# A change to a kernel

A Trainium2 kernel in Tile for eight cores. Each change is traced through the code before it is run; then its result is given, and at the end why.

## The inputs

From the reference program:

~~~python
kernel_name = 'mk_flamingo_gated_d1_seqx_r8_65349a'
~~~

The reference program's inputs, by name, type and shape, before any split over the cores:

~~~text
x: bfloat16 [32, 128, 128]
ctx_1024: bfloat16 [32, 128, 128]
mask_BxS2_ff0: bfloat16 [32, 128]
g_xattn: bfloat16 [1]
g_ffn: bfloat16 [1]
L0_xattn_wq: bfloat16 [128, 128]
L0_xattn_bq: bfloat16 [128]
L0_xattn_wk: bfloat16 [128, 128]
L0_xattn_bk: bfloat16 [128]
L0_xattn_wv: bfloat16 [128, 128]
L0_xattn_bv: bfloat16 [128]
L0_xattn_wo: bfloat16 [128, 128]
L0_xattn_bo: bfloat16 [128]
L0_ffn_gate_w: bfloat16 [128, 8]
L0_ffn_w1: bfloat16 [8, 128, 512]
L0_ffn_w3: bfloat16 [8, 128, 512]
L0_ffn_w2: bfloat16 [8, 512, 128]
~~~

## The kernel

This version passes the check below.

~~~python
import numpy as np
import ml_dtypes
import concourse.bass as bass
from concourse import mybir
from concourse.libnrt import PhysicalAddress, get_dma_mask_from_physical, logical_to_physical_core_id
AX = ("core_a", "core_b", "hbm")
BF = mybir.dt.bfloat16
F32 = mybir.dt.float32
U32 = mybir.dt.uint32
ALU = mybir.AluOpType
ACT = mybir.ActivationFunctionType
NB, S, D, H, DK, E, F = 4, 128, 128, 16, 8, 8, 512
NC = F // 128
def input_shard_spec():
    return {"x": (AX, None, None), "ctx_1024": (AX, None, None), "mask_BxS2_ff0": (AX, None)}
def send_mask(src, dst):
    full = get_dma_mask_from_physical(src, dst)
    engines = [i for i in range(16) if full >> i & 1]
    if len(engines) > 8:
        engines = engines[::2]
    return sum(1 << i for i in engines)
def constants():
    i = np.arange(128)
    window = (np.abs(i[:, None] - i[None, :]) <= 32) | (i[:, None] < 16) | (i[None, :] < 16)
    neg = np.where(window, 0.0, -30000.0)
    cb = np.concatenate([np.eye(128), neg], 1).astype(ml_dtypes.bfloat16)
    hm = ((i[:, None] // 8) % 4 == np.arange(4)[None, :]).astype(np.float32)
    io = np.tile(np.arange(8, dtype=np.float32), (128, 1))
    cf = np.concatenate([np.eye(128, dtype=np.float32), hm, io], 1).astype(np.float32)
    return cb, cf
def kernel(tc, ins, outs):
    nc = tc.nc
    out = outs[0]
    ov = out.rearrange("(r b) t d -> b t r d", b=NB)
    cb_np, cf_np = constants()
    cb_d, cf_d = nc.inline_tensor(cb_np, name="const_bf"), nc.inline_tensor(cf_np, name="const_f32")
    V, A, P, T, SP = nc.vector, nc.scalar, nc.gpsimd, nc.tensor, nc.sync
    with (
        tc.sbuf_pool(name="const", bufs=1) as cst,
        tc.sbuf_pool(name="keep", bufs=1) as keep,
        tc.sbuf_pool(name="work", bufs=3) as wk,
        tc.psum_pool(name="big", bufs=5) as pbig,
        tc.psum_pool(name="misc", bufs=3) as pmisc,
    ):
        X = cst.tile([128, NB, D], BF, name="X")
        C = cst.tile([128, NB, D], BF, name="C")
        CB = cst.tile([128, 256], BF, name="CB")
        CF = cst.tile([128, 140], F32, name="CF")
        WQ = cst.tile([128, 128], BF, name="WQ")
        WK = cst.tile([128, 128], BF, name="WK")
        WV = cst.tile([128, 128], BF, name="WV")
        WO = cst.tile([128, 128], BF, name="WO")
        GW = cst.tile([128, 8], BF, name="GW")
        MK = cst.tile([128, NB], BF, name="MK")
        BQ = cst.tile([128, 1], BF, name="BQ")
        BK = cst.tile([128, 1], BF, name="BK")
        BV = cst.tile([128, 1], BF, name="BV")
        BO = cst.tile([1, 128], BF, name="BO")
        GG = cst.tile([128, 2], BF, name="GG")
        W1 = cst.tile([128, E, F], BF, name="W1")
        W3 = cst.tile([128, E, F], BF, name="W3")
        W2 = cst.tile([128, E, NC, D], BF, name="W2")
        SP.dma_start(out=X[:], in_=ins["x"].rearrange("b t d -> t b d"))
        A.dma_start(out=CB[:], in_=cb_d[:])
        A.dma_start(out=C[:], in_=ins["ctx_1024"].rearrange("b t d -> t b d"))
        SP.dma_start(out=WK[:], in_=ins["L0_xattn_wk"][:])
        SP.dma_start(out=WQ[:], in_=ins["L0_xattn_wq"][:])
        P.dma_start(out=BK[:], in_=ins["L0_xattn_bk"][:].unsqueeze(1))
        P.dma_start(out=BQ[:], in_=ins["L0_xattn_bq"][:].unsqueeze(1))
        A.dma_start(out=WV[:], in_=ins["L0_xattn_wv"][:])
        P.dma_start(out=MK[:], in_=ins["mask_BxS2_ff0"].rearrange("b s -> s b"))
        SP.dma_start(out=CF[:], in_=cf_d[:])
        P.dma_start(out=GG[:, 0:1], in_=ins["g_xattn"][:].unsqueeze(0).broadcast_to([128, 1]))
        P.dma_start(out=GG[:, 1:2], in_=ins["g_ffn"][:].unsqueeze(0).broadcast_to([128, 1]))
        SP.dma_start(out=WO[:], in_=ins["L0_xattn_wo"][:])
        P.dma_start(out=BV[:], in_=ins["L0_xattn_bv"][:].unsqueeze(1))
        P.dma_start(out=BO[:], in_=ins["L0_xattn_bo"][:].unsqueeze(0))
        P.dma_start(out=GW[:], in_=ins["L0_ffn_gate_w"][:])
        for lo, hi in ((0, 2), (2, 8)):
            SP.dma_start(out=W1[:, lo:hi], in_=ins["L0_ffn_w1"][lo:hi].rearrange("e d f -> d e f"))
            SP.dma_start(out=W3[:, lo:hi], in_=ins["L0_ffn_w3"][lo:hi].rearrange("e d f -> d e f"))
            SP.dma_start(out=W2[:, lo:hi], in_=ins["L0_ffn_w2"][lo:hi].rearrange("e (p c) d -> p e c d", c=NC))
        IDB, NEG = CB[:, 0:128], CB[:, 128:256]
        IDF, HM, IOT = CF[:, 0:128], CF[:, 128:132], CF[:, 132:140]
        G = [keep.tile([128, 8, D], BF, name=f"G{b}") for b in range(NB)]
        HALF = cst.tile([128, 1], F32, name="HALF")
        P.memset(HALF[:], -0.5)
        ONES = cst.tile([1, 128], BF, name="ONES")
        P.memset(ONES[:], 1.0)
        for b in range(NB):
            P.memset(G[b][:], 0.0)
        TG = cst.tile([128, 2], F32, name="TG")
        EM = cst.tile([128, NB], F32, name="EM")
        A.activation(TG[:], GG[:], ACT.Tanh)
        A.activation(EM[:], MK[:], ACT.Exp)
        TGH = cst.tile([128, 1], F32, name="TGH")
        P.tensor_scalar(TGH[:], TG[:, 1:2], 0.5, None, ALU.mult)
        XT = cst.tile([128, NB, 128], BF, name="XT")
        CT = cst.tile([128, NB, 128], BF, name="CT")
        XN = cst.tile([128, NB, D], BF, name="XN")
        st = cst.tile([128, NB, 6], F32, name="st")
        mv = cst.tile([128, NB, 2], F32, name="mv")
        rs = cst.tile([128, NB], F32, name="rs")
        ct_ps = pmisc.tile([128, NB, 128], BF, name="ct_ps", tag="m")
        for b in range(NB):
            T.transpose(ct_ps[:, b], C[:, b], IDB)
        A.copy(CT[:], ct_ps[:])
        def rstd(dst, var):
            P.tensor_scalar(dst, var, 1e-5, None, ALU.add)
            P.tensor_tensor(dst, dst, HALF[:].broadcast_to(list(dst.shape)), ALU.pow)
        for b in range(NB):
            V.bn_stats(st[:, b], X[:, b])
            V.bn_aggr(mv[:, b], st[:, b])
        for h in range(2):
            rstd(rs[:, 2 * h:2 * h + 2], mv[:, 2 * h:2 * h + 2, 1])
        for h in range(2):
            xt_ps = pmisc.tile([128, 2, 128], BF, name="xt_ps", tag="m")
            for b in (2 * h, 2 * h + 1):
                V.tensor_scalar(XN[:, b], X[:, b], mv[:, b, 0:1], rs[:, b:b + 1], ALU.subtract, ALU.mult)
                T.transpose(xt_ps[:, b - 2 * h], XN[:, b], IDB)
            V.tensor_copy(XT[:, 2 * h:2 * h + 2], xt_ps[:])
        KT = cst.tile([128, NB, 128], BF, name="KT")
        QT = cst.tile([128, NB, 128], BF, name="QT")
        QX = cst.tile([128, NB, 4, 128], BF, name="QX")
        VX = cst.tile([128, NB, H, DK + 1], BF, name="VX")
        k_ps = pbig.tile([128, NB, 128], F32, name="k_ps", tag="b")
        T.matmul(k_ps[:], WK[:], CT[:], start=True, stop=True)
        A.activation(KT[:], k_ps[:], ACT.Identity, bias=BK[:])
        v_ps = pbig.tile([128, NB, 128], F32, name="v_ps", tag="b")
        for b in range(NB):
            T.matmul(v_ps[:, b], CT[:, b], WV[:], start=True, stop=True)
            V.tensor_scalar(VX[:, b, :, 0:DK], v_ps[:, b].rearrange("p (h k) -> p h k", h=H), EM[:, b:b + 1], None, ALU.mult)
        P.tensor_copy(VX[:, :, :, DK], EM[:].unsqueeze(2).broadcast_to([128, NB, H]))
        for h in range(2):
            hb = slice(2 * h, 2 * h + 2)
            q_ps = pbig.tile([128, 2, 128], F32, name="q_ps", tag="b")
            T.matmul(q_ps[:], WQ[:], XT[:, hb], start=True, stop=True)
            A.activation(QT[:, hb], q_ps[:], ACT.Identity, bias=BQ[:])
            for v in range(4):
                V.tensor_scalar(QX[:, hb, v], QT[:, hb], HM[:, v:v + 1], None, ALU.mult)
        X1 = cst.tile([128, NB, D], F32, name="X1")
        BVB = cst.tile([128, 128], BF, name="BVB")
        BR = cst.tile([128, 128], F32, name="BR")
        WOF = cst.tile([128, 128], F32, name="WOF")
        GWF = cst.tile([128, 8], F32, name="GWF")
        P.tensor_copy(WOF[:], WO[:])
        P.tensor_copy(GWF[:], GW[:])
        P.tensor_copy(BVB[:], BV[:].broadcast_to([128, 128]))
        b_ps = pmisc.tile([128, 128], F32, name="b_ps", tag="m")
        T.matmul(b_ps[:], BVB[:], WO[:], start=True, stop=False)
        T.matmul(b_ps[:], ONES[:], BO[:], start=False, stop=True)
        V.tensor_scalar(BR[:], b_ps[:], TG[:, 0:1], None, ALU.mult)
        P.tensor_tensor(X1[:], X[:], BR[:].unsqueeze(1).broadcast_to([128, NB, 128]), ALU.add)
        RD = cst.tile([128, NB, H], F32, name="RD")
        ACC = cst.tile([128, NB, D], F32, name="ACC")
        ACC2 = cst.tile([128, NB, D], F32, name="ACC2")
        NT = cst.tile([128, NB, 128], BF, name="NT")
        GWT = cst.tile([128, NB, E], F32, name="GWT")
        last_exp = None
        for b in range(NB):
            PT = wk.tile([128, 4, 4, 128], BF, name="PT")
            for g in range(4):
                s_ps = pbig.tile([128, 4, 128], F32, name="s_ps", tag="b")
                T.matmul(s_ps[:], IDB, NEG.unsqueeze(1).broadcast_to([128, 4, 128]), start=True, stop=False)
                rows = slice(32 * g, 32 * g + 32)
                T.matmul(s_ps[:], KT[rows, b], QX[rows, b], start=False, stop=True)
                last_exp = A.activation(PT[:, g], s_ps[:], ACT.Exp, scale=float(1.0 / np.sqrt(DK)))
            o_ps = pmisc.tile([128, H, DK + 1], F32, name="o_ps", tag="m")
            for h in range(H):
                T.matmul(o_ps[:, h], PT[:, h // 4, h % 4], VX[:, b, h], start=True, stop=True)
            V.reciprocal(RD[:, b], o_ps[:, :, DK])
            O = wk.tile([128, H, DK], F32, name="O")
            V.tensor_tensor(O[:], o_ps[:, :, 0:DK], RD[:, b].unsqueeze(2).broadcast_to([128, H, DK]), ALU.mult)
            ot_ps = pmisc.tile([128, 128], F32, name="ot_ps", tag="m")
            T.transpose(ot_ps[:], O[:].rearrange("p h k -> p (h k)"), IDF)
            OT = wk.tile([128, 128], F32, name="OT")
            V.tensor_copy(OT[:], ot_ps[:])
            w_ps = pmisc.tile([128, 128], F32, name="w_ps", tag="m")
            T.matmul(w_ps[:], OT[:], WOF[:], start=True, stop=True)
            V.scalar_tensor_tensor(ACC[:, b], w_ps[:], TG[:, 0:1], X1[:, b], ALU.mult, ALU.add)
            st2 = wk.tile([128, 6], F32, name="st2")
            mv2 = wk.tile([128, 2], F32, name="mv2")
            rs2 = wk.tile([128, 1], F32, name="rs2")
            V.bn_stats(st2[:], ACC[:, b])
            V.bn_aggr(mv2[:], st2[:])
            rstd(rs2[:], mv2[:, 1:2])
            N2 = wk.tile([128, 128], F32, name="N2")
            V.tensor_scalar(N2[:], ACC[:, b], mv2[:, 0:1], rs2[:], ALU.subtract, ALU.mult)
            n_ps = pmisc.tile([128, 128], F32, name="n_ps", tag="m")
            T.transpose(n_ps[:], N2[:], IDF)
            V.tensor_copy(NT[:, b], n_ps[:])
            NTF = wk.tile([128, 128], F32, name="NTF")
            A.copy(NTF[:], n_ps[:])
            l_ps = pmisc.tile([128, 8], F32, name="l_ps", tag="m")
            T.matmul(l_ps[:], NTF[:], GWF[:], start=True, stop=True)
            lg = wk.tile([128, 8], F32, name="lg")
            V.tensor_copy(lg[:], l_ps[:])
            top = wk.tile([128, 8], F32, name="top")
            V.max(top[:], lg[:])
            idx = wk.tile([128, 8], U32, name="idx")
            V.max_index(idx[:], top[:], lg[:])
            idf = wk.tile([128, 2], F32, name="idf")
            P.tensor_copy(idf[:], idx[:, 0:2])
            dl = wk.tile([128, 1], F32, name="dl")
            P.tensor_tensor(dl[:], top[:, 0:1], top[:, 1:2], ALU.subtract)
            th = wk.tile([128, 1], F32, name="th")
            A.activation(th[:], dl[:], ACT.Tanh, scale=0.5)
            ww = wk.tile([128, 2], F32, name="ww")
            P.tensor_scalar(ww[:, 0:1], th[:], 1.0, TGH[:], ALU.add, ALU.mult)
            P.tensor_tensor(ww[:, 1:2], TG[:, 1:2], ww[:, 0:1], ALU.subtract)
            g0 = wk.tile([128, 8], F32, name="g0")
            g1 = wk.tile([128, 8], F32, name="g1")
            P.tensor_scalar(g0[:], IOT, idf[:, 0:1], ww[:, 0:1], ALU.is_equal, ALU.mult)
            P.tensor_scalar(g1[:], IOT, idf[:, 1:2], ww[:, 1:2], ALU.is_equal, ALU.mult)
            P.tensor_tensor(GWT[:, b], g0[:], g1[:], ALU.add)
        R = cst.tile([128, NB, D], BF, name="R")
        with tc.collective(replica_groups=[list(range(8))], shared_outs=[g[:] for g in G], sems=NB) as cc:
            for b in range(NB):
                for e in range(E):
                    h1 = pbig.tile([128, NC, 128], F32, name="h1", tag="b")
                    h3 = pbig.tile([128, NC, 128], F32, name="h3", tag="b")
                    w1v = W1[:, e].rearrange("d (p c) -> d c p", c=NC)
                    w3v = W3[:, e].rearrange("d (p c) -> d c p", c=NC)
                    for c in range(NC):
                        T.matmul(h1[:, c], w1v[:, c], NT[:, b], start=True, stop=True)
                    for c in range(NC):
                        T.matmul(h3[:, c], w3v[:, c], NT[:, b], start=True, stop=True)
                    sl = wk.tile([128, NC, 128], BF, name="sl")
                    with tc.issue_after(last_exp.ins):
                        A.activation(sl[:], h1[:], ACT.Silu)
                    hh = wk.tile([128, NC, 128], BF, name="hh")
                    V.tensor_tensor(hh[:], h3[:], sl[:], ALU.mult)
                    y = pmisc.tile([128, 128], F32, name="y", tag="m")
                    for c in range(NC):
                        T.matmul(y[:], hh[:, c], W2[:, e, c], start=(c == 0), stop=(c == NC - 1))
                    if e % 2 == 0:
                        V.scalar_tensor_tensor(ACC[:, b], y[:], GWT[:, b, e:e + 1], ACC[:, b], ALU.mult, ALU.add)
                    else:
                        ya = wk.tile([128, 128], F32, name="ya")
                        dst = ACC2[:, b] if e == 1 else ya[:]
                        A.activation(dst, y[:], ACT.Copy, scale=GWT[:, b, e:e + 1])
                        if e > 1:
                            P.tensor_tensor(ACC2[:, b], ACC2[:, b], ya[:], ALU.add)
                V.tensor_tensor(R[:, b], ACC[:, b], ACC2[:, b], ALU.add)
                for arm in tc.SwitchCoreId([mybir.EngineType.Pool]):
                    rank = arm.logical % 8
                    if rank == 0:
                        cc.wait_entry_barrier(synchronizes=[G[b][:]])
                        P.tensor_copy(G[b][:, 0, :], R[:, b])
                        cc.wait_inc(cc.sems[b], 7 * 8, acquire=[G[b][:]])
                    else:
                        root = logical_to_physical_core_id(arm.logical - rank, arm.node_id_4, trn_type="TRN2")
                        pa = PhysicalAddress.from_phys(root, node_id=arm.node_id_4)
                        cc.remote_dma(G[b][:, rank, :], R[:, b], remote_sem=cc.sems[b], pid=pa.pnc,
                                      routing_id=pa.rid, dma_engine_mask=send_mask(arm.pa.phys, root))
                SP.dma_start(out=ov[b], in_=G[b][:])
~~~

## The check

Each version is built for the chip and then run in the instruction-level simulator with its race detector on. The run must end, and the outputs must be finite and agree with the reference within bounds. A version can fail by a data race, a semaphore race, a deadlock, NaN or inf, wrong values, a read of memory that it has not written, or a refusal by the build. The simulator fills memory that was never written with NaN and refuses most reads of bytes that still belong to an earlier tile. Tile gives a tile its slot at its first write; tiles of one tag take their slots in the order in which the code first writes them, while other ready work may be reordered; a deadlock over slots is found when the kernel is built. The race detector takes semaphore waits and drains, with what follows from them, as order. Queue order serves between TensorE's matmuls and transposes, except in the row-tile case below; on another engine it does not order a compute instruction's write after an earlier compute instruction's read, whatever the distance. It also counts as data races, when nothing orders them, two engines on one PSUM bank and 32-partition quadrant, reads included; two matmuls from different row tiles of one tiling mode into one bank and quadrant; and two Pool instructions in which different Q7 cores both read or both write the same 16 partitions, the cores being counted from each operand's start partition. A wait on an engine's compute instruction covers its earlier compute instructions. Most reads of SBUF or PSUM bytes last written under another tensor's name are refused, padding included.

## Change 1, to the kernel above

~~~diff
--- before.py
+++ after.py
@@ -22,8 +22,8 @@
 def constants():
     i = np.arange(128)
     window = (np.abs(i[:, None] - i[None, :]) <= 32) | (i[:, None] < 16) | (i[None, :] < 16)
-    neg = np.where(window, 0.0, -30000.0)
-    cb = np.concatenate([np.eye(128), neg], 1).astype(ml_dtypes.bfloat16)
+    keep = window.astype(np.float32)
+    cb = np.concatenate([np.eye(128), keep], 1).astype(ml_dtypes.bfloat16)
     hm = ((i[:, None] // 8) % 4 == np.arange(4)[None, :]).astype(np.float32)
     io = np.tile(np.arange(8, dtype=np.float32), (128, 1))
     cf = np.concatenate([np.eye(128, dtype=np.float32), hm, io], 1).astype(np.float32)
@@ -37,182 +37,169 @@
     V, A, P, T, SP = nc.vector, nc.scalar, nc.gpsimd, nc.tensor, nc.sync
     with (
         tc.sbuf_pool(name="const", bufs=1) as cst,
-        tc.sbuf_pool(name="keep", bufs=1) as keep,
         tc.sbuf_pool(name="work", bufs=3) as wk,
         tc.psum_pool(name="big", bufs=5) as pbig,
         tc.psum_pool(name="misc", bufs=3) as pmisc,
     ):
-        X = cst.tile([128, NB, D], BF, name="X")
-        C = cst.tile([128, NB, D], BF, name="C")
-        CB = cst.tile([128, 256], BF, name="CB")
-        CF = cst.tile([128, 140], F32, name="CF")
-        WQ = cst.tile([128, 128], BF, name="WQ")
-        WK = cst.tile([128, 128], BF, name="WK")
-        WV = cst.tile([128, 128], BF, name="WV")
-        WO = cst.tile([128, 128], BF, name="WO")
-        GW = cst.tile([128, 8], BF, name="GW")
-        MK = cst.tile([128, NB], BF, name="MK")
-        BQ = cst.tile([128, 1], BF, name="BQ")
-        BK = cst.tile([128, 1], BF, name="BK")
-        BV = cst.tile([128, 1], BF, name="BV")
-        BO = cst.tile([1, 128], BF, name="BO")
-        GG = cst.tile([128, 2], BF, name="GG")
-        W1 = cst.tile([128, E, F], BF, name="W1")
-        W3 = cst.tile([128, E, F], BF, name="W3")
-        W2 = cst.tile([128, E, NC, D], BF, name="W2")
-        SP.dma_start(out=X[:], in_=ins["x"].rearrange("b t d -> t b d"))
-        A.dma_start(out=CB[:], in_=cb_d[:])
+        def sb(shape, dt, name):
+            return cst.tile(shape, dt, name=name)
+        X = [sb([128, 2, D], BF, f"X{h}") for h in range(2)]
+        C = sb([128, NB, D], BF, "C")
+        CB, CF = sb([128, 256], BF, "CB"), sb([128, 140], F32, "CF")
+        WQ, WK, WV, WO = (sb([128, 128], BF, n) for n in ("WQ", "WK", "WV", "WO"))
+        GW, MK = sb([128, 8], BF, "GW"), sb([128, NB], BF, "MK")
+        BQ, BK, BV = (sb([128, 1], BF, n) for n in ("BQ", "BK", "BV"))
+        BO, GG = sb([1, 128], BF, "BO"), sb([128, 2], BF, "GG")
+        W1, W3 = sb([128, E, F], BF, "W1"), sb([128, E, F], BF, "W3")
+        W2 = sb([128, E, NC, D], BF, "W2")
+        xv = ins["x"].rearrange("b t d -> t b d")
+        SP.dma_start(out=X[0][:], in_=xv[:, 0:2])
         A.dma_start(out=C[:], in_=ins["ctx_1024"].rearrange("b t d -> t b d"))
-        SP.dma_start(out=WK[:], in_=ins["L0_xattn_wk"][:])
+        SP.dma_start(out=CB[:], in_=cb_d[:])
+        A.dma_start(out=WK[:], in_=ins["L0_xattn_wk"][:])
+        P.dma_start(out=BK[:], in_=ins["L0_xattn_bk"][:].unsqueeze(1))
+        SP.dma_start(out=X[1][:], in_=xv[:, 2:4])
+        A.dma_start(out=WV[:], in_=ins["L0_xattn_wv"][:])
         SP.dma_start(out=WQ[:], in_=ins["L0_xattn_wq"][:])
-        P.dma_start(out=BK[:], in_=ins["L0_xattn_bk"][:].unsqueeze(1))
-        P.dma_start(out=BQ[:], in_=ins["L0_xattn_bq"][:].unsqueeze(1))
-        A.dma_start(out=WV[:], in_=ins["L0_xattn_wv"][:])
         P.dma_start(out=MK[:], in_=ins["mask_BxS2_ff0"].rearrange("b s -> s b"))
+        SP.dma_start(out=BQ[:], in_=ins["L0_xattn_bq"][:].unsqueeze(1))
         SP.dma_start(out=CF[:], in_=cf_d[:])
         P.dma_start(out=GG[:, 0:1], in_=ins["g_xattn"][:].unsqueeze(0).broadcast_to([128, 1]))
         P.dma_start(out=GG[:, 1:2], in_=ins["g_ffn"][:].unsqueeze(0).broadcast_to([128, 1]))
         SP.dma_start(out=WO[:], in_=ins["L0_xattn_wo"][:])
-        P.dma_start(out=BV[:], in_=ins["L0_xattn_bv"][:].unsqueeze(1))
-        P.dma_start(out=BO[:], in_=ins["L0_xattn_bo"][:].unsqueeze(0))
-        P.dma_start(out=GW[:], in_=ins["L0_ffn_gate_w"][:])
+        SP.dma_start(out=BV[:], in_=ins["L0_xattn_bv"][:].unsqueeze(1))
+        SP.dma_start(out=BO[:], in_=ins["L0_xattn_bo"][:].unsqueeze(0))
+        SP.dma_start(out=GW[:], in_=ins["L0_ffn_gate_w"][:])
         for lo, hi in ((0, 2), (2, 8)):
             SP.dma_start(out=W1[:, lo:hi], in_=ins["L0_ffn_w1"][lo:hi].rearrange("e d f -> d e f"))
             SP.dma_start(out=W3[:, lo:hi], in_=ins["L0_ffn_w3"][lo:hi].rearrange("e d f -> d e f"))
             SP.dma_start(out=W2[:, lo:hi], in_=ins["L0_ffn_w2"][lo:hi].rearrange("e (p c) d -> p e c d", c=NC))
-        IDB, NEG = CB[:, 0:128], CB[:, 128:256]
+        IDB, WM = CB[:, 0:128], CB[:, 128:256]
         IDF, HM, IOT = CF[:, 0:128], CF[:, 128:132], CF[:, 132:140]
-        G = [keep.tile([128, 8, D], BF, name=f"G{b}") for b in range(NB)]
-        HALF = cst.tile([128, 1], F32, name="HALF")
-        P.memset(HALF[:], -0.5)
-        ONES = cst.tile([1, 128], BF, name="ONES")
-        P.memset(ONES[:], 1.0)
-        for b in range(NB):
-            P.memset(G[b][:], 0.0)
-        TG = cst.tile([128, 2], F32, name="TG")
-        EM = cst.tile([128, NB], F32, name="EM")
-        A.activation(TG[:], GG[:], ACT.Tanh)
-        A.activation(EM[:], MK[:], ACT.Exp)
-        TGH = cst.tile([128, 1], F32, name="TGH")
-        P.tensor_scalar(TGH[:], TG[:, 1:2], 0.5, None, ALU.mult)
-        XT = cst.tile([128, NB, 128], BF, name="XT")
-        CT = cst.tile([128, NB, 128], BF, name="CT")
-        XN = cst.tile([128, NB, D], BF, name="XN")
-        st = cst.tile([128, NB, 6], F32, name="st")
-        mv = cst.tile([128, NB, 2], F32, name="mv")
-        rs = cst.tile([128, NB], F32, name="rs")
+        HALF, ONES, warm = sb([128, 2], F32, "HALF"), sb([1, 128], BF, "ONES"), sb([128, 2], F32, "warm")
+        V.memset(HALF[:], -0.5)
+        V.memset(ONES[:], 1.0)
+        A.activation(warm[:], HALF[:], ACT.Exp)
+        CT, XT = sb([128, NB, 128], BF, "CT"), sb([128, NB, 128], BF, "XT")
+        KT, QT = sb([128, NB, 128], BF, "KT"), sb([128, NB, 128], BF, "QT")
+        QX, VX = sb([128, NB, 4, 128], BF, "QX"), sb([128, NB, H, DK + 1], BF, "VX")
+        XN = sb([128, NB, D], BF, "XN")
+        st, mv, rs = sb([128, NB, 6], F32, "st"), sb([128, NB, 2], F32, "mv"), sb([128, NB], F32, "rs")
+        TG, EM, TGH = sb([128, 2], F32, "TG"), sb([128, NB], F32, "EM"), sb([128, 1], F32, "TGH")
+        def rstd(dst, var):
+            P.tensor_scalar(dst, var, 1e-5, None, ALU.add)
+            P.tensor_tensor(dst, dst, HALF[:, 0:dst.shape[1]], ALU.pow)
+        for h in range(2):
+            for b in (2 * h, 2 * h + 1):
+                V.bn_stats(st[:, b], X[h][:, b - 2 * h])
+                V.bn_aggr(mv[:, b], st[:, b])
+            rstd(rs[:, 2 * h:2 * h + 2], mv[:, 2 * h:2 * h + 2, 1])
         ct_ps = pmisc.tile([128, NB, 128], BF, name="ct_ps", tag="m")
         for b in range(NB):
             T.transpose(ct_ps[:, b], C[:, b], IDB)
         A.copy(CT[:], ct_ps[:])
-        def rstd(dst, var):
-            P.tensor_scalar(dst, var, 1e-5, None, ALU.add)
-            P.tensor_tensor(dst, dst, HALF[:].broadcast_to(list(dst.shape)), ALU.pow)
-        for b in range(NB):
-            V.bn_stats(st[:, b], X[:, b])
-            V.bn_aggr(mv[:, b], st[:, b])
-        for h in range(2):
-            rstd(rs[:, 2 * h:2 * h + 2], mv[:, 2 * h:2 * h + 2, 1])
-        for h in range(2):
-            xt_ps = pmisc.tile([128, 2, 128], BF, name="xt_ps", tag="m")
-            for b in (2 * h, 2 * h + 1):
-                V.tensor_scalar(XN[:, b], X[:, b], mv[:, b, 0:1], rs[:, b:b + 1], ALU.subtract, ALU.mult)
-                T.transpose(xt_ps[:, b - 2 * h], XN[:, b], IDB)
-            V.tensor_copy(XT[:, 2 * h:2 * h + 2], xt_ps[:])
-        KT = cst.tile([128, NB, 128], BF, name="KT")
-        QT = cst.tile([128, NB, 128], BF, name="QT")
-        QX = cst.tile([128, NB, 4, 128], BF, name="QX")
-        VX = cst.tile([128, NB, H, DK + 1], BF, name="VX")
         k_ps = pbig.tile([128, NB, 128], F32, name="k_ps", tag="b")
         T.matmul(k_ps[:], WK[:], CT[:], start=True, stop=True)
         A.activation(KT[:], k_ps[:], ACT.Identity, bias=BK[:])
-        v_ps = pbig.tile([128, NB, 128], F32, name="v_ps", tag="b")
-        for b in range(NB):
-            T.matmul(v_ps[:, b], CT[:, b], WV[:], start=True, stop=True)
-            V.tensor_scalar(VX[:, b, :, 0:DK], v_ps[:, b].rearrange("p (h k) -> p h k", h=H), EM[:, b:b + 1], None, ALU.mult)
-        P.tensor_copy(VX[:, :, :, DK], EM[:].unsqueeze(2).broadcast_to([128, NB, H]))
         for h in range(2):
             hb = slice(2 * h, 2 * h + 2)
+            xt_ps = pmisc.tile([128, 2, 128], BF, name="xt_ps", tag="m")
+            for b in (2 * h, 2 * h + 1):
+                V.tensor_scalar(XN[:, b], X[h][:, b - 2 * h], mv[:, b, 0:1], rs[:, b:b + 1], ALU.subtract, ALU.mult)
+                T.transpose(xt_ps[:, b - 2 * h], XN[:, b], IDB)
+            V.tensor_copy(XT[:, hb], xt_ps[:])
             q_ps = pbig.tile([128, 2, 128], F32, name="q_ps", tag="b")
             T.matmul(q_ps[:], WQ[:], XT[:, hb], start=True, stop=True)
             A.activation(QT[:, hb], q_ps[:], ACT.Identity, bias=BQ[:])
             for v in range(4):
                 V.tensor_scalar(QX[:, hb, v], QT[:, hb], HM[:, v:v + 1], None, ALU.mult)
-        X1 = cst.tile([128, NB, D], F32, name="X1")
-        BVB = cst.tile([128, 128], BF, name="BVB")
-        BR = cst.tile([128, 128], F32, name="BR")
-        WOF = cst.tile([128, 128], F32, name="WOF")
-        GWF = cst.tile([128, 8], F32, name="GWF")
-        P.tensor_copy(WOF[:], WO[:])
-        P.tensor_copy(GWF[:], GW[:])
-        P.tensor_copy(BVB[:], BV[:].broadcast_to([128, 128]))
-        b_ps = pmisc.tile([128, 128], F32, name="b_ps", tag="m")
-        T.matmul(b_ps[:], BVB[:], WO[:], start=True, stop=False)
-        T.matmul(b_ps[:], ONES[:], BO[:], start=False, stop=True)
-        V.tensor_scalar(BR[:], b_ps[:], TG[:, 0:1], None, ALU.mult)
-        P.tensor_tensor(X1[:], X[:], BR[:].unsqueeze(1).broadcast_to([128, NB, 128]), ALU.add)
-        RD = cst.tile([128, NB, H], F32, name="RD")
-        ACC = cst.tile([128, NB, D], F32, name="ACC")
-        ACC2 = cst.tile([128, NB, D], F32, name="ACC2")
-        NT = cst.tile([128, NB, 128], BF, name="NT")
-        GWT = cst.tile([128, NB, E], F32, name="GWT")
+        A.activation(EM[:], MK[:], ACT.Exp)
+        v_ps = pbig.tile([128, NB, 128], F32, name="v_ps", tag="b")
+        for b in range(NB):
+            T.matmul(v_ps[:, b], CT[:, b], WV[:], start=True, stop=True)
+        for b in range(NB):
+            V.tensor_scalar(VX[:, b, :, 0:DK], v_ps[:, b].rearrange("p (h k) -> p h k", h=H), EM[:, b:b + 1], None, ALU.mult)
+        P.tensor_copy(VX[:, :, :, DK], EM[:].unsqueeze(2).broadcast_to([128, NB, H]))
+        X1, BVB = sb([128, NB, D], F32, "X1"), sb([128, 128], BF, "BVB")
+        BR, WOF, GWF = sb([128, 128], F32, "BR"), sb([128, 128], F32, "WOF"), sb([128, 8], F32, "GWF")
+        def residual():
+            A.activation(TG[:], GG[:], ACT.Tanh)
+            P.tensor_scalar(TGH[:], TG[:, 1:2], 0.5, None, ALU.mult)
+            P.tensor_copy(BVB[:], BV[:].broadcast_to([128, 128]))
+            P.tensor_copy(WOF[:], WO[:])
+            P.tensor_copy(GWF[:], GW[:])
+            b_ps = pmisc.tile([128, 128], F32, name="b_ps", tag="m")
+            T.matmul(b_ps[:], BVB[:], WO[:], start=True, stop=False)
+            T.matmul(b_ps[:], ONES[:], BO[:], start=False, stop=True)
+            V.tensor_scalar(BR[:], b_ps[:], TG[:, 0:1], None, ALU.mult)
+            for h in range(2):
+                P.tensor_tensor(X1[:, 2 * h:2 * h + 2], X[h][:], BR[:].unsqueeze(1).broadcast_to([128, 2, 128]), ALU.add)
+        RD = sb([128, NB, H], F32, "RD")
+        ACC, ACC2 = sb([128, NB, D], F32, "ACC"), sb([128, NB, D], F32, "ACC2")
+        NT, GWT = sb([128, NB, 128], BF, "NT"), sb([128, NB, E], F32, "GWT")
+        PT = {}
         last_exp = None
-        for b in range(NB):
-            PT = wk.tile([128, 4, 4, 128], BF, name="PT")
+        def scores(b):
+            nonlocal last_exp
+            PT[b] = wk.tile([128, 4, 4, 128], BF, name="PT")
             for g in range(4):
                 s_ps = pbig.tile([128, 4, 128], F32, name="s_ps", tag="b")
-                T.matmul(s_ps[:], IDB, NEG.unsqueeze(1).broadcast_to([128, 4, 128]), start=True, stop=False)
                 rows = slice(32 * g, 32 * g + 32)
-                T.matmul(s_ps[:], KT[rows, b], QX[rows, b], start=False, stop=True)
-                last_exp = A.activation(PT[:, g], s_ps[:], ACT.Exp, scale=float(1.0 / np.sqrt(DK)))
-            o_ps = pmisc.tile([128, H, DK + 1], F32, name="o_ps", tag="m")
+                T.matmul(s_ps[:], KT[rows, b], QX[rows, b], start=True, stop=True)
+                last_exp = A.activation(PT[b][:, g], s_ps[:], ACT.Exp, scale=float(1.0 / np.sqrt(DK)))
+                V.tensor_tensor(PT[b][:, g], PT[b][:, g], WM.unsqueeze(1).broadcast_to([128, 4, 128]), ALU.mult)
+        def attend(b):
+            fp = pmisc.tile([128, 512], F32, name="fp", tag="m")
+            o_ps = fp[:, 0:144].rearrange("p (h k) -> p h k", h=H)
+            ot_ps, w_ps, n_ps, l_ps = fp[:, 144:272], fp[:, 272:400], fp[:, 0:128], fp[:, 400:408]
             for h in range(H):
-                T.matmul(o_ps[:, h], PT[:, h // 4, h % 4], VX[:, b, h], start=True, stop=True)
+                T.matmul(o_ps[:, h], PT[b][:, h // 4, h % 4], VX[:, b, h], start=True, stop=True)
             V.reciprocal(RD[:, b], o_ps[:, :, DK])
             O = wk.tile([128, H, DK], F32, name="O")
             V.tensor_tensor(O[:], o_ps[:, :, 0:DK], RD[:, b].unsqueeze(2).broadcast_to([128, H, DK]), ALU.mult)
-            ot_ps = pmisc.tile([128, 128], F32, name="ot_ps", tag="m")
-            T.transpose(ot_ps[:], O[:].rearrange("p h k -> p (h k)"), IDF)
+            T.transpose(ot_ps, O[:].rearrange("p h k -> p (h k)"), IDF)
             OT = wk.tile([128, 128], F32, name="OT")
-            V.tensor_copy(OT[:], ot_ps[:])
-            w_ps = pmisc.tile([128, 128], F32, name="w_ps", tag="m")
-            T.matmul(w_ps[:], OT[:], WOF[:], start=True, stop=True)
-            V.scalar_tensor_tensor(ACC[:, b], w_ps[:], TG[:, 0:1], X1[:, b], ALU.mult, ALU.add)
-            st2 = wk.tile([128, 6], F32, name="st2")
-            mv2 = wk.tile([128, 2], F32, name="mv2")
-            rs2 = wk.tile([128, 1], F32, name="rs2")
+            V.tensor_copy(OT[:], ot_ps)
+            T.matmul(w_ps, OT[:], WOF[:], start=True, stop=True)
+            V.scalar_tensor_tensor(ACC[:, b], w_ps, TG[:, 0:1], X1[:, b], ALU.mult, ALU.add)
+            st2, mv2, rs2 = (wk.tile([128, n], F32, name=f"ln{n}") for n in (6, 2, 1))
             V.bn_stats(st2[:], ACC[:, b])
             V.bn_aggr(mv2[:], st2[:])
             rstd(rs2[:], mv2[:, 1:2])
             N2 = wk.tile([128, 128], F32, name="N2")
             V.tensor_scalar(N2[:], ACC[:, b], mv2[:, 0:1], rs2[:], ALU.subtract, ALU.mult)
-            n_ps = pmisc.tile([128, 128], F32, name="n_ps", tag="m")
-            T.transpose(n_ps[:], N2[:], IDF)
-            V.tensor_copy(NT[:, b], n_ps[:])
+            T.transpose(n_ps, N2[:], IDF)
+            V.tensor_copy(NT[:, b], n_ps)
             NTF = wk.tile([128, 128], F32, name="NTF")
-            A.copy(NTF[:], n_ps[:])
-            l_ps = pmisc.tile([128, 8], F32, name="l_ps", tag="m")
-            T.matmul(l_ps[:], NTF[:], GWF[:], start=True, stop=True)
-            lg = wk.tile([128, 8], F32, name="lg")
-            V.tensor_copy(lg[:], l_ps[:])
-            top = wk.tile([128, 8], F32, name="top")
+            V.tensor_copy(NTF[:], n_ps)
+            T.matmul(l_ps, NTF[:], GWF[:], start=True, stop=True)
+            lg, top = wk.tile([128, 8], F32, name="lg"), wk.tile([128, 8], F32, name="top")
+            idx, idf = wk.tile([128, 8], U32, name="idx"), wk.tile([128, 2], F32, name="idf")
+            V.tensor_copy(lg[:], l_ps)
             V.max(top[:], lg[:])
-            idx = wk.tile([128, 8], U32, name="idx")
             V.max_index(idx[:], top[:], lg[:])
-            idf = wk.tile([128, 2], F32, name="idf")
             P.tensor_copy(idf[:], idx[:, 0:2])
-            dl = wk.tile([128, 1], F32, name="dl")
+            dl, th, ww = (wk.tile([128, n], F32, name=nm) for n, nm in ((1, "dl"), (1, "th"), (2, "ww")))
             P.tensor_tensor(dl[:], top[:, 0:1], top[:, 1:2], ALU.subtract)
-            th = wk.tile([128, 1], F32, name="th")
             A.activation(th[:], dl[:], ACT.Tanh, scale=0.5)
-            ww = wk.tile([128, 2], F32, name="ww")
             P.tensor_scalar(ww[:, 0:1], th[:], 1.0, TGH[:], ALU.add, ALU.mult)
             P.tensor_tensor(ww[:, 1:2], TG[:, 1:2], ww[:, 0:1], ALU.subtract)
-            g0 = wk.tile([128, 8], F32, name="g0")
-            g1 = wk.tile([128, 8], F32, name="g1")
+            g0, g1 = wk.tile([128, 8], F32, name="g0"), wk.tile([128, 8], F32, name="g1")
             P.tensor_scalar(g0[:], IOT, idf[:, 0:1], ww[:, 0:1], ALU.is_equal, ALU.mult)
             P.tensor_scalar(g1[:], IOT, idf[:, 1:2], ww[:, 1:2], ALU.is_equal, ALU.mult)
             P.tensor_tensor(GWT[:, b], g0[:], g1[:], ALU.add)
+        scores(0)
+        residual()
+        scores(1)
+        attend(0)
+        scores(2)
+        attend(1)
+        scores(3)
+        attend(2)
+        attend(3)
+        G = [sb([128, 8, D], BF, f"G{b}") for b in range(NB)]
+        for b in range(NB):
+            P.memset(G[b][:], 0.0)
         R = cst.tile([128, NB, D], BF, name="R")
         with tc.collective(replica_groups=[list(range(8))], shared_outs=[g[:] for g in G], sems=NB) as cc:
             for b in range(NB):
~~~

### Trace

1. Hunks in order.
- `constants()`: the second half of CB becomes a 0/1 window instead of 0/-30000.
- Pools: `keep` goes away; G moves to `cst`, allocated and zeroed after the attends.
- Tiles: helper `sb`; X becomes two tiles X[0], X[1]; HALF widens to [128,2]; `warm` is new.
- DMAs: other queues and order.
- HALF and ONES memsets move from Pool to VectorE. TG, TGH and the bias work move into `residual()`.
- Scores: the identity/NEG matmul is gone; a VectorE multiply by WM follows the exp.
- `attend`: one PSUM tile `fp` (tag "m") holds o, ot, w, n and l. NTF is copied by VectorE.
- Order: scores run up to two batches ahead of attends; PT is a dict.

2. Names and tags. `sb` calls `cst.tile(shape, dt, name=name)` from one line with bufs=1. Would all tiles share one slot? In the passing kernel `G = [keep.tile(... name=f"G{b}") ...]` builds four tiles at one line with bufs=1, all live together, so the slot group follows `name`. All names given to `sb` differ (X0, X1, G0..G3 and so on). In `attend`, ln6, ln2, ln1, dl, th and ww differ too. `last_exp = None` stands in `kernel` before `scores`, so `nonlocal` binds. The `keep` inside `constants` is local, and no other use of the pool is left.

3. Inputs. `xv[:, 0:2]` fills X[0] with batches 0,1 and `xv[:, 2:4]` fills X[1]. Readers use `X[h][:, b - 2 * h]`: b=0 gives X[0][:,0], b=2 gives X[1][:,0], b=3 gives X[1][:,1]. X1 is filled by halves with the same h. Every other loaded tile keeps its loads before its first reader in program order. The moved DMAs neither cast nor transpose, so SP and ACT queues may carry them.

4. `rstd`. `HALF[:, 0:dst.shape[1]]`: dst `rs[:, 0:2]` takes two columns, `rs2[:]` one. VectorE writes all of HALF first, and Tile emits the wait to Pool. All operands start at partition 0, so each Q7 core stays in its own sixteen partitions. `warm` reads HALF and is read by nobody; exp(-0.5) is finite.

5. V path. EM is now written before the VX multiplies; the four v_ps matmuls come before the four reads. Each has start=True on its own 128 columns of one bank, and clearing written bits leaves earlier data in place, as the Trainium skill's PSUM page states. VX column 8 is still written by Pool from EM.

6. Scores. For b=0, g=0: KT[0:32,0] as [32,128] against QX[0:32,0] as [32,4,128] fills [128,512] fp32, exactly one bank. With the NEG matmul gone, start=True on this one opens the group, so nothing stale is added. Do adjacent row tiles collide? g=0..3 use row groups 0, 32, 64, 96, each with its own s_ps. Five slots serve tag "b", and a later tile can reuse a bank only once the tile that holds it is released. That tile's matmul waits for the previous owner's exp on ACT, and the exp waited for its matmul. Semaphores order two row tiles in one bank.

7. Mask value. PT holds keys on partitions, then head and query. `WM.unsqueeze(1).broadcast_to([128, 4, 128])` is indexed key by query, and the window is symmetric. Before, masked entries became exp(about -10600), that is 0; now exp(score) times 0. Can inf times 0 arise? It would need score/sqrt(8) above about 88. Unmasked pairs come from the same normalised x and context, and nothing suggests such sizes outside the window alone. The product is the same, and the denominator column is computed from masked PT, so normalisation agrees.

8. In-place multiply. ACT writes `PT[b][:, g]`, VectorE rewrites the same pattern, TensorE reads it. These are tile accesses, so RAW and WAW waits are generated. Input and output coincide exactly, element for element; both SBUF inputs start in quadrant 0.

9. PT slots, bufs=3. First writes are PT0, PT1, PT2, PT3. PT3's first exp needs PT0 released, after the o matmuls of attend(0). Program order is scores(0), scores(1), attend(0), scores(2), attend(1), scores(3). attend(0) needs PT0, VX, WOF, TG and X1, all produced without PT3. The chain has no way back.

10. The `fp` bank. 512 fp32 is 2 KiB, one bank. Ranges: o 0:144, ot 144:272, w 272:400, l 400:408, n 0:128 over o. Trace of b=0: sixteen matmuls write o; reciprocal and multiply read it on VectorE; the transpose to ot needs O, which ends the last o read. The reciprocal precedes through RD. The OT copy reads ot; the w matmul needs OT. ACC reads w; the n transpose needs N2, after ACC.

11. Is the overwrite of o by n ordered? N2 descends from ACC, w, OT and O, so both readers of o are done. After n come two VectorE reads, NT and NTF. The l matmul writes the same bank and needs NTF directly; could it meet the NT read? NT precedes it in the program on the same bank, and Tile serialises two engines there; a wait on the later NTF copy also covers an earlier one. No ACT access of fp remains. Columns 408:512 are never read. Every group in fp is a single matmul, so bit clearing costs no partial sum.

12. Slots of tag "m", bufs=3. First-write order: ct, xt0, xt1, b_ps, fp0..fp3, then y. ct is freed by CT's copy, xt by XT's, b_ps by BR. fp0's last access is the lg copy, which needs no later "m" tile. Tag "b" runs k, q0, q1, v, sixteen s_ps, then h1/h3; each is freed by its readers.

13. `residual()` runs in code before any attend, so TG, TGH, WOF, GWF and X1 are written first. `last_exp` ends as the g=3 exp of batch 3; the Silu edge points backward to work that needs no Silu.

14. G. Four tiles of [128,1024] bf16, zeroed by Pool before `tc.collective(... shared_outs ...)`. Is the zeroing ordered before remote writes? The memsets are traced before the collective takes these tiles, as before; only their distance shrinks. The printed wait `cc.wait_entry_barrier(synchronizes=[G[b][:]])` names the same bytes, and peers' sends and the 7*8 count are untouched. How the ready signal is built is not printed; its dependence on the tile accesses does not change with position. SBUF growth is negligible.

15. Weighing. No fault was followed to an end. The riskiest new access is the n transpose over the o columns of the shared bank; it is closed by `T.transpose(n_ps, N2[:], IDF)`, whose input descends from every earlier read. Next is the G move, which rests on the collective's tracked order. A pass is forecast.

Verdict before the run: it passes the check (chance of passing: 88 in 100).

### Result

The version deadlocked.

~~~text
concourse.bass_interp.DeadlockException: Deadlock detected!
Tile X1_225 (needed by I-261, InstTensorTensor from kernel.py::136) is waiting for a slot of tag 'X1' (without tag= or offset=, a tile's tag is its name) of pool 'const' (bufs=1); all of that tag's slots are held by X1_107.
Tile fp_491 (needed by I-492, InstMatmult from kernel.py::156) is waiting for a slot of tag 'm' of pool 'misc' (bufs=3); all of that tag's slots are held by fp_280, fp_356, fp_432.
If the tiles on a line above must be live at the same time, raise bufs= for their tag or give some of them another tag.
Core 0, ins I-304, InstTensorScalarPtr from kernel.py::164 deadlocked waiting for instruction I-261, InstTensorTensor from kernel.py::136 to complete in instruction I-304
Core 0, ins I-308, InstBNStats from kernel.py::166 deadlocked waiting for instruction I-304, InstTensorScalarPtr from kernel.py::164 to complete in instruction I-308
Core 0, ins I-309, InstBNStatsAggregate from kernel.py::167 deadlocked waiting for instruction I-308, InstBNStats from kernel.py::166 to complete in instruction I-309
Core 0, ins I-310, InstTensorScalarPtr from kernel.py::90 deadlocked waiting for instruction I-309, InstBNStatsAggregate from kernel.py::167 to complete in instruction I-310
Core 0, ins I-311, InstTensorTensor from kernel.py::91 deadlocked waiting for instruction I-310, InstTensorScalarPtr from kernel.py::90 to complete in instruction I-311
Core 0, ins I-313, InstTensorScalarPtr from kernel.py::170 deadlocked waiting for instruction I-309, InstBNStatsAggregate from kernel.py::167 to complete in instruction I-313
Core 0, ins I-313, InstTensorScalarPtr from kernel.py::170 deadlocked waiting for instruction I-311, InstTensorTensor from kernel.py::91 to complete in instruction I-313
Core 0, ins I-313, InstTensorScalarPtr from kernel.py::170 deadlocked waiting for instruction I-304, InstTensorScalarPtr from kernel.py::164 to complete in instruction I-313
[cut]
~~~

## Trying a fix

The message says `X1_225` waits for a slot of tag 'X1' in pool 'const' (bufs=1), held by `X1_107`. Without `tag=` or `offset=`, a tile's tag is its name. The change builds the input halves with `f"X{h}"`, so the second is "X1", and `sb([128, NB, D], F32, "X1")` asks the same pool for "X1". The slot is free only after the last read of `X[1]`, which is the second add in `residual()`, and that add itself writes the new tile. That is a cycle. Step 2 counted X0 and X1 as distinct without the residual tile. I-304, likely the first `ACC[:, b]` write, waits for I-261, and the three held `fp` tiles follow from that. Both tiles are live together, so the halves need their own names; no other name given to `sb` repeats.

~~~diff
--- before.py
+++ after.py
@@ -44,5 +44,5 @@
         def sb(shape, dt, name):
             return cst.tile(shape, dt, name=name)
-        X = [sb([128, 2, D], BF, f"X{h}") for h in range(2)]
+        X = [sb([128, 2, D], BF, f"XH{h}") for h in range(2)]
         C = sb([128, NB, D], BF, "C")
         CB, CF = sb([128, 256], BF, "CB"), sb([128, 140], F32, "CF")
~~~

With tags XH0 and XH1, the fp32 tile X1 is alone on its slot, so both adds of `residual()` can run, ACC follows, and the `fp` tiles are released in turn for the fourth attend. SBUF grows by one 512-byte row per partition, which is small. The remaining risk is a fault that the build stopped short of showing: the shared `fp` bank, the later zeroing of G, or the masked product. Each traces as ordered, so a pass is likely. Chance of passing: 88 in 100.

The patched version passed the check.

The pass confirms the shared name as the fault and shows no second one behind it under the check; the patched version was not run on a chip. The rename cures the fault: each tile gets its own slot, no order is added and no overlap or part of the change is given up. The cost is 512 bytes per partition. No single hunk was tested alone, and no other name repeats in the pool `const`.

## Why change 1 failed

The deciding rule is the one that the message prints: without `tag=` or `offset=`, a tile's tag is its name, and with `bufs=1` one slot serves each name. Tiles under one name are then safe only if the earlier one is done with before the later one's first write. Before the change the whole input was a single tile named "X", so the residual tile "X1" had its tag to itself.

On a chip. The build stops while the instructions are being ordered, so no program exists and nothing reaches a chip.

The trace in hindsight. Step 2 failed. It reached the right rule, "the slot group follows `name`", then wrote "All names given to `sb` differ (X0, X1, G0..G3 and so on)" without comparing the expanded f-string with the literal names. Both clashing lines are printed in the change.

Step 3 even spoke of X[1] and X1 in one paragraph, treating them as Python objects and not as tags. Step 9 counted X1 among inputs "all produced without PT3", and step 13 had it written before any attend. That is so in code order, but the tile never got the slot for its first write. Step 12 said rightly that the last access of `fp0` needs no later tile of tag "m", but took for granted that its attend could run.

Step 15's forecast of a pass fell with step 2. The patched version left the risks that it named, the n transpose and the move of G, as they were, and passed. One smaller gap: step 14 calls the SBUF growth negligible without a sum.

To carry over. When a change splits a tile into a list named by f-string in a bufs=1 pool, expand every generated name and compare it with every literal name in that pool; on a match, check whether the first tile's last reader itself writes the second tile or depends on the second tile's first write.
